# A change to a kernel

A Trainium2 kernel in Tile for eight cores. Each change is traced through the code before it is run; then its result is given, and at the end why.

## The inputs

From the reference program:

~~~python
kernel_name = 'mk_prb_d1_jaxref_r4_c44b06'
~~~

The reference program's inputs, by name, type and shape, before any split over the cores:

~~~text
L0_attn_x: bfloat16 [2, 2048, 256]
L0_attn_W_Q: bfloat16 [16, 64, 256]
L0_attn_b_Q: bfloat16 [16, 64]
L0_attn_W_K: bfloat16 [16, 64, 256]
L0_attn_b_K: bfloat16 [16, 64]
L0_attn_W_V: bfloat16 [16, 64, 256]
L0_attn_b_V: bfloat16 [16, 64]
L0_attn_W_O: bfloat16 [16, 256, 64]
L0_attn_b_O: bfloat16 [256]
L0_ffn_router_weight: bfloat16 [32, 256]
L0_ffn_e_score_correction_bias: bfloat16 [32]
L0_ffn_gate_up_proj: bfloat16 [32, 256, 256]
L0_ffn_down_proj: bfloat16 [32, 256, 128]
L0_ffn_shared_gate: bfloat16 [512, 256]
L0_ffn_shared_up: bfloat16 [512, 256]
L0_ffn_shared_down: bfloat16 [256, 512]
~~~

## The kernel

This version passes the check below.

~~~python
import numpy as np
import ml_dtypes
import concourse.bass as bass
import concourse.tile as tile
from concourse import mybir
from concourse.kernels.custom_comms.mesh import (
    tile_mesh_allgather_device,
    tile_mesh_alltoall_device,
    tile_mesh_reducescatter_device,
)
BF = mybir.dt.bfloat16
F32 = mybir.dt.float32
I32 = mybir.dt.int32
ALU = mybir.AluOpType
ACTF = mybir.ActivationFunctionType
AX = mybir.AxisListType
GROUPS = [list(range(8))]
ROW = 288
ONES2 = float(np.array([0x3F803F80], np.uint32).view(np.float32)[0])
def input_shard_spec():
    heads = ("core_b", "hbm")
    every = ("core_a", "core_b", "hbm")
    return {
        "L0_attn_W_Q": (heads, None, None),
        "L0_attn_W_K": (heads, None, None),
        "L0_attn_W_V": (heads, None, None),
        "L0_attn_b_Q": (heads, None),
        "L0_attn_b_K": (heads, None),
        "L0_ffn_gate_up_proj": (every, None, None),
        "L0_ffn_down_proj": (every, None, None),
    }
def _consts():
    bf = ml_dtypes.bfloat16
    p = np.arange(128)
    ident = np.eye(128)
    same = (p[:, None] // 64) == (p[None, :] // 64)
    tri = (same & (p[:, None] <= p[None, :])).astype(np.float32)
    e = p // 32
    pre = ((e[:, None] == e[None, :]) & (p[:, None] < p[None, :])).astype(np.float32)
    alle = (e[:, None] == e[None, :]).astype(np.float32)
    cbf = np.stack([ident, tri, pre, alle], axis=1).astype(bf)
    j = (p % 32) // 8
    r = p % 8
    base = r * 8 + j * 2
    cf = np.zeros((128, 28), np.float32)
    cf[:, 0] = base
    cf[:, 1] = base + 1
    cf[:, 2] = 4096 + p
    cf[:, 4:20] = (np.arange(16)[None, :] % 4) * 128 + p[:, None]
    for k in range(4):
        cf[:, 20 + k] = e == k
        cf[:, 24 + k] = -1.0 * (e == k)
    return cbf, cf
def kernel(tc: tile.TileContext, ins: dict, outs: list) -> None:
    nc = tc.nc
    out = outs[0]
    x = ins["L0_attn_x"]
    cbf_np, cf_np = _consts()
    cbf_d = nc.inline_tensor(cbf_np, name="cbf_const")
    cf_d = nc.inline_tensor(cf_np, name="cf_const")
    tab_mine = nc.dram_tensor("tab_mine", [512, ROW], BF)
    tab_all = nc.dram_tensor("tab_all", [4096, ROW], BF)
    part_d = nc.dram_tensor("part_d", [4096 + 128, 256], BF)
    rout_d = nc.dram_tensor("rout_d", [512, 256], BF)
    from contextlib import ExitStack
    ctx = ExitStack()
    sb = ctx.enter_context(tc.sbuf_pool(name="sb", bufs=1))
    wk = ctx.enter_context(tc.sbuf_pool(name="wk", bufs=2))
    pp = ctx.enter_context(tc.psum_pool(name="pp", bufs=1))
    ET = mybir.EngineType
    def ps_s():
        return pp.tile([128, 512], F32, name="ps_s", tag="s", bufs=5)
    def ps_r(dt=F32, n=512):
        return pp.tile([128, n], dt, name="ps_r", tag="r", bufs=3)
    ps_st = ps_mi = ps_r
    with ctx, nc.allow_non_contiguous_dma(reason="small loads"), tc.manual_schedule(
        engines={ET.PE, ET.Activation, ET.DVE, ET.Pool, ET.SP}
    ):
        def load_T(eng, name, src, rows, cols):
            t = sb.tile([128, cols // 128, rows], BF, name=name)
            eng.dma_start_transpose(out=t[:], in_=src)
            return t
        pid = nc.sync.partition_id()
        xf = x.rearrange("b t d -> (b t) d")
        xt = []
        for c in range(4):
            t = sb.tile([128, 4, 256], BF, name=f"xt{c}")
            nc.sync.dma_start(
                out=t[:],
                in_=xf[bass.ds(pid // 4 * 2048 + c * 512, 512), :].rearrange("(t p) d -> p t d", p=128),
            )
            xt.append(t)
        wkT = load_T(nc.scalar, "wkT", ins["L0_attn_W_K"].rearrange("h k d -> (h k) d"), 256, 256)
        wqT = load_T(nc.scalar, "wqT", ins["L0_attn_W_Q"].rearrange("h k d -> (h k) d"), 256, 256)
        wvT = load_T(nc.scalar, "wvT", ins["L0_attn_W_V"].rearrange("h k d -> (h k) d"), 256, 256)
        cb = sb.tile([128, 4, 128], BF, name="cb")
        nc.gpsimd.dma_start(out=cb[:], in_=cbf_d[:, :, :])
        ident, tri, pre_m, alle = cb[:, 0, :], cb[:, 1, :], cb[:, 2, :], cb[:, 3, :]
        bqk = sb.tile([128, 4], BF, name="bqk")
        nc.gpsimd.dma_start(out=bqk[:, 2:4], in_=ins["L0_attn_b_K"].rearrange("(a h) k -> (h k) a", a=2))
        nc.gpsimd.dma_start(out=bqk[:, 0:2], in_=ins["L0_attn_b_Q"].rearrange("(a h) k -> (h k) a", a=2))
        pidg = nc.gpsimd.partition_id()
        xo = sb.tile([128, 4, 256], BF, name="xo")
        for b in range(2):
            nc.sync.dma_start(
                out=xo[b * 64:(b + 1) * 64, :, :],
                in_=x[b, :, :].rearrange("(j r p) d -> r p j d", r=8, p=64)[bass.ds(pid, 1), :, :, :].rearrange("r p j d -> (r p) j d"),
            )
        cf = sb.tile([128, 28], F32, name="cf")
        nc.sync.dma_start(out=cf[:], in_=cf_d[:, :])
        eb = sb.tile([128, 32], BF, name="eb")
        nc.sync.dma_start(out=eb[:], in_=ins["L0_ffn_e_score_correction_bias"][:].unsqueeze(0).broadcast_to([128, 32]))
        rwT = load_T(nc.sync, "rwT", ins["L0_ffn_router_weight"][:, :], 32, 256)
        wo_n = sb.tile([128, 2, 16, 64], BF, name="wo_n")
        for dt_ in range(2):
            nc.sync.dma_start(
                out=wo_n[:, dt_, :, :],
                in_=ins["L0_attn_W_O"][:, dt_ * 128:(dt_ + 1) * 128, :].rearrange("h d k -> d h k"),
            )
        sgT = load_T(nc.sync, "sgT", ins["L0_ffn_shared_gate"][:, :], 512, 256)
        suT = load_T(nc.sync, "suT", ins["L0_ffn_shared_up"][:, :], 512, 256)
        sdT = load_T(nc.sync, "sdT", ins["L0_ffn_shared_down"][:, :], 256, 512)
        guT = load_T(nc.sync, "guT", ins["L0_ffn_gate_up_proj"].rearrange("e o h -> (e o) h"), 1024, 256)
        dnT = load_T(nc.sync, "dnT", ins["L0_ffn_down_proj"].rearrange("e h i -> (e h) i"), 1024, 128)
        woT = sb.tile([128, 8, 256], BF, name="woT")
        for dt_ in range(2):
            nc.sync.dma_start_transpose(
                out=woT[:, :, dt_ * 128:(dt_ + 1) * 128],
                in_=wo_n[:, dt_, :, :].rearrange("p h k -> p (h k)"),
            )
        bv = sb.tile([128, 8], BF, name="bv")
        nc.sync.dma_start(out=bv[:], in_=ins["L0_attn_b_V"].rearrange("(a h) k -> (h k) a", a=8))
        bo = sb.tile([128, 256], BF, name="bo")
        nc.sync.dma_start(out=bo[:], in_=ins["L0_attn_b_O"][:].unsqueeze(0).broadcast_to([128, 256]))
        wz = sb.tile([128, 512], BF, name="wz")
        nc.gpsimd.memset(wz[:], 0.0)
        def warm_pe(n, w=512):
            for _ in range(n):
                for k in range(2):
                    ps = ps_s()
                    nc.tensor.matmul(out=ps[:, 0:w], lhsT=wz[:, 0:128], rhs=wz[:, 0:w], start=True, stop=True)
        warm_pe(10)
        QA = [sb.tile([128, 2048], BF, name=f"QA{h}") for h in range(4)]
        KA = [sb.tile([128, 2048], BF, name=f"KA{h}") for h in range(4)]
        V = sb.tile([128, 16, 4, 65], BF, name="V")
        for h in range(4):
            lo = (1 - h % 2) * 64
            nc.vector.memset(QA[h][lo:lo + 64, :].bitcast(F32), 0.0)
            nc.gpsimd.memset(KA[h][lo:lo + 64, :].bitcast(F32), ONES2)
        mcols = [sb.tile([128, 128], BF, name=f"mcol{k}") for k in range(6)]
        for t in mcols:
            nc.gpsimd.memset(t[:], 0.0)
        nc.gpsimd.memset(V[:, :, :, 64:65], 1.0)
        zt = sb.tile([128, 256], BF, name="zt")
        nc.gpsimd.memset(zt[:], 0.0)
        nc.sync.dma_start(
            out=part_d[:, :].rearrange("(n p) c -> p n c", p=128),
            in_=zt[:].unsqueeze(1).broadcast_to([128, 33, 256]),
        )
        iota5 = sb.tile([128, 512], F32, name="iota5")
        nc.gpsimd.iota(iota5[:], [[1, 512]], base=0, channel_multiplier=0, allow_small_or_imprecise_dtypes=True)
        warm = sb.tile([128, 1], F32, name="warm")
        nc.vector.memset(warm[:], 1.0)
        eps = sb.tile([128, 1], F32, name="eps")
        nc.vector.memset(eps[:], 1e-5)
        nc.scalar.activation(out=warm[:], in_=warm[:], func=ACTF.Sqrt)
        bqf = sb.tile([128, 4], F32, name="bqf")
        bq8 = sb.tile([128, 2], F32, name="bq8")
        nc.gpsimd.tensor_copy(out=bqf[:], in_=bqk[:])
        nc.gpsimd.tensor_scalar(out=bq8[:], in0=bqf[:, 0:2], scalar1=0.125, scalar2=None, op0=ALU.mult)
        def ln_stats(src, nm):
            st = wk.tile([128, 4, 6], F32, name=f"st_{nm}", tag="lnst")
            mv = sb.tile([128, 4, 2], F32, name=f"mv_{nm}")
            for i in range(4):
                nc.vector.bn_stats(out=st[:, i, :], in_=src[:, i, :])
            for i in range(4):
                nc.vector.bn_aggr(out=mv[:, i, :], in_=st[:, i, :])
            rs = sb.tile([128, 4], F32, name=f"rs_{nm}")
            nc.scalar.activation(out=rs[:], in_=mv[:, :, 1], func=ACTF.Sqrt, bias=eps[:, 0:1])
            return mv, rs
        xnT = [sb.tile([128, 2, 512], BF, name=f"xnT{c}") for c in range(4)]
        def ln_chunk(c, mv, rs):
            nc.vector.reciprocal(out=rs[:], in_=rs[:])
            xn = wk.tile([128, 4, 256], BF, name="xn")
            for i in (3, 0, 1, 2):
                (nc.gpsimd if i == 3 else nc.vector).tensor_scalar(
                    out=xn[:, i, :], in0=xt[c][:, i, :], scalar1=mv[:, i, 0:1], scalar2=rs[:, i:i + 1],
                    op0=ALU.subtract, op1=ALU.mult,
                )
            pt = ps_st(BF, 1024)
            for dt_ in range(2):
                for i in range(4):
                    nc.tensor.transpose(
                        out=pt[:, dt_ * 512 + i * 128: dt_ * 512 + (i + 1) * 128],
                        in_=xn[:, i, dt_ * 128:(dt_ + 1) * 128], identity=ident,
                    )
            return pt
        def kq_mm(ps, wT, c, pr):
            for dt_ in range(2):
                nc.tensor.matmul(
                    out=ps, lhsT=wT[:, dt_, pr * 128:(pr + 1) * 128], rhs=xnT[c][:, dt_, :],
                    start=dt_ == 0, stop=dt_ == 1,
                )
        def k_evac(ps, c, pr):
            for par in range(2):
                rows = slice(par * 64, par * 64 + 64)
                nc.scalar.activation(
                    out=KA[2 * pr + par][rows, c * 512:(c + 1) * 512], in_=ps[rows], func=ACTF.Identity,
                    bias=bqf[rows, 2 + pr:3 + pr], scale=1.0,
                )
        def q_evac(ps, c, pr):
            for par in range(2):
                rows = slice(par * 64, par * 64 + 64)
                nc.scalar.activation(
                    out=QA[2 * pr + par][rows, c * 512:(c + 1) * 512], in_=ps[rows], func=ACTF.Identity,
                    bias=bq8[rows, pr:pr + 1], scale=0.125,
                )
        def k_pair(c, pr):
            ps = ps_mi()
            kq_mm(ps[:], wkT, c, pr)
            k_evac(ps[:], c, pr)
        def q_pair(c, pr):
            ps = ps_mi()
            kq_mm(ps[:], wqT, c, pr)
            q_evac(ps[:], c, pr)
        def v_half(c, hf, ps):
            for k in range(2):
                i = hf * 2 + k
                for dt_ in range(2):
                    nc.tensor.matmul(
                        out=ps[:, k * 256:(k + 1) * 256], lhsT=xnT[c][:, dt_, i * 128:(i + 1) * 128],
                        rhs=wvT[:, dt_, :], start=dt_ == 0, stop=dt_ == 1,
                    )
            nc.scalar.activation(
                out=V[:, c * 4 + hf * 2:c * 4 + hf * 2 + 2, :, 0:64],
                in_=ps.rearrange("p (t h k) -> p t h k", t=2, h=4), func=ACTF.Copy,
            )
        stages = [(c, pr) for c in range(4) for pr in range(2)]
        items = [(s, qt) for s in range(8) for qt in range(4)]
        NI = len(items)
        mxs = {}
        def unit(t, kc):
            s, qt = items[t]
            c, pr = stages[s]
            q0 = c * 512 + qt * 128
            if kc == 0:
                mxs[t] = wk.tile([128, 2, 4], F32, name="mx", bufs=6)
            ps = [ps_s(), ps_s()]
            for k in range(2):
                h = 2 * pr + (1 - k)
                rows = slice((1 - k) * 64, (1 - k) * 64 + 64)
                nc.tensor.matmul(
                    out=ps[k][:], lhsT=QA[h][rows, q0:q0 + 128], rhs=KA[h][rows, kc * 512:(kc + 1) * 512],
                    start=True, stop=True,
                )
            for k in range(2):
                nc.vector.tensor_reduce(out=mxs[t][:, k, kc:kc + 1], in_=ps[k][:], axis=AX.X, op=ALU.max)
        def fin_max(t):
            s, qt = items[t]
            c, pr = stages[s]
            q0 = c * 512 + qt * 128
            mc = mcols[t % 6]
            nc.vector.tensor_reduce(
                out=mc[:].rearrange("p (a b) -> p a b", a=2)[:, :, 0], in_=mxs[t][:], axis=AX.X, op=ALU.max, negate=True)
        def fin_pe(t):
            s, qt = items[t]
            c, pr = stages[s]
            q0 = c * 512 + qt * 128
            pt = ps_mi(BF, 128)
            nc.tensor.transpose(out=pt[:], in_=mcols[t % 6][:], identity=ident)
            nc.scalar.activation(out=QA[2 * pr][64:65, q0:q0 + 128], in_=pt[64:65, :], func=ACTF.Copy)
            nc.scalar.activation(out=QA[2 * pr + 1][0:1, q0:q0 + 128], in_=pt[0:1, :], func=ACTF.Copy)
        sts = {}
        avs = {}
        pts = {}
        Ons = {}
        def st_step(g):
            t, k = divmod(g, 8)
            s, qt = items[t]
            c, pr = stages[s]
            h = 2 * pr + k // 4
            q0 = c * 512 + qt * 128
            ps = ps_st()
            for m in range(4):
                kt = (k % 4) * 4 + m
                nc.tensor.matmul(
                    out=ps[:, m * 128:(m + 1) * 128], lhsT=KA[h][:, kt * 128:(kt + 1) * 128],
                    rhs=QA[h][:, q0:q0 + 128], start=True, stop=True,
                )
            pt = wk.tile([128, 512], BF, name="pt", bufs=12)
            nc.scalar.activation(out=pt[:], in_=ps[:], func=ACTF.Exp)
            pts[g] = pt
        def av_burst(j, steps=range(4)):
            t, par = divmod(j, 2)
            s, qt = items[t]
            c, pr = stages[s]
            h = 2 * pr + par
            if steps[0] == 0:
                avs[j] = ps_r(F32, 65)
            av = avs[j]
            for i in steps:
                pt = pts.pop(4 * j + i)
                for m in range(4):
                    kt = i * 4 + m
                    nc.tensor.matmul(
                        out=av[:], lhsT=pt[:, m * 128:(m + 1) * 128], rhs=V[:, kt, h, :],
                        start=kt == 0, stop=kt == 15,
                    )
            if steps[-1] == 3:
                av_fin(t, par, avs.pop(j))
        a2a_src = [sb.tile([128, 8, 64], BF, name=f"a2s{s}") for s in range(8)]
        a2a_dst = [sb.tile([128, 8, 64], BF, name=f"a2d{s}") for s in range(8)]
        avcs = {}
        def av_fin(t, par, av):
            s, qt = items[t]
            if par == 0:
                avcs[t] = wk.tile([128, 2, 65], F32, name="avc")
            avc = avcs[t]
            nc.scalar.activation(out=avc[:, par, :], in_=av[:], func=ACTF.Copy)
            if par == 0:
                return
            rl = wk.tile([128, 2], F32, name="rl")
            nc.vector.reciprocal(out=rl[:], in_=avc[:, :, 64])
            if qt == 0:
                Ons[s] = wk.tile([128, 4, 2, 64], BF, name="On")
            nc.gpsimd.tensor_tensor(
                out=Ons[s][:, qt, :, :], in0=avc[:, :, 0:64],
                in1=rl[:].unsqueeze(2).broadcast_to([128, 2, 64]), op=ALU.mult,
            )
        def a2a(s):
            pt = ps_mi(BF, 512)
            On = Ons.pop(s)
            for qt in range(4):
                nc.tensor.transpose(
                    out=pt[:, qt * 128:(qt + 1) * 128], in_=On[:, qt, :, :].rearrange("p a b -> p (a b)"), identity=ident)
            nc.scalar.activation(out=a2a_src[s][:].rearrange("p r t -> p (r t)"), in_=pt[:], func=ACTF.Copy)
            tile_mesh_alltoall_device(tc, a2a_dst[s][:], a2a_src[s][:], replica_groups=GROUPS)
        xnf = sb.tile([128, 4, 256], F32, name="xnf")
        tab = sb.tile([128, 4, ROW], BF, name="tab")
        xlo = sb.tile([128, 4, 256], BF, name="xlo")
        xoT = sb.tile([128, 2, 512], BF, name="xoT")
        xlT = sb.tile([128, 2, 512], BF, name="xlT")
        mr = sb.tile([128, 8, 16], BF, name="mr")
        pre = sb.tile([128, 4, 256], F32, name="pre")
        def own_ln():
            mv, rs = stat
            nc.vector.reciprocal(out=rs[:], in_=rs[:])
            for i in range(4):
                nc.vector.tensor_scalar(
                    out=xnf[:, i, :], in0=xo[:, i, :], scalar1=mv[:, i, 0:1], scalar2=rs[:, i:i + 1],
                    op0=ALU.subtract, op1=ALU.mult,
                )
            nc.gpsimd.tensor_copy(out=tab[:, :, 0:256], in_=xnf[:])
            nc.gpsimd.tensor_tensor(out=xlo[:], in0=xnf[:], in1=tab[:, :, 0:256], op=ALU.subtract)
        def own_T(src, dst):
            pt = ps_mi(BF, 1024)
            for dt_ in range(2):
                for i in range(4):
                    nc.tensor.transpose(
                        out=pt[:, dt_ * 512 + i * 128: dt_ * 512 + (i + 1) * 128],
                        in_=src[:, i, dt_ * 128:(dt_ + 1) * 128], identity=ident,
                    )
            nc.vector.tensor_copy(out=dst[:].rearrange("p a t -> p (a t)"), in_=pt[:])
        def router():
            plg = ps_mi(F32, 128)
            for i in range(4):
                n = 0
                for src in (xoT, xlT):
                    for dt_ in range(2):
                        nc.tensor.matmul(
                            out=plg[:, i * 32:(i + 1) * 32], lhsT=src[:, dt_, i * 128:(i + 1) * 128],
                            rhs=rwT[:, dt_, :], start=n == 0, stop=n == 3,
                        )
                        n += 1
            sc = sb.tile([128, 4, 32], F32, name="sc")
            nc.scalar.activation(out=sc[:].rearrange("p a b -> p (a b)"), in_=plg[:], func=ACTF.Exp, scale=-1.0)
            nc.vector.tensor_scalar(out=sc[:], in0=sc[:], scalar1=1.0, scalar2=None, op0=ALU.add)
            nc.vector.reciprocal(out=sc[:], in_=sc[:])
            scb = sb.tile([128, 4, 32], F32, name="scb")
            nc.vector.tensor_tensor(out=scb[:], in0=sc[:], in1=eb[:].unsqueeze(1).broadcast_to([128, 4, 32]), op=ALU.add)
            mx8 = sb.tile([128, 4, 8], F32, name="mx8")
            for i in range(4):
                nc.vector.max(out=mx8[:, i, :], in_=scb[:, i, :])
            msk = sb.tile([128, 4, 32], F32, name="msk")
            nc.vector.tensor_tensor(out=msk[:], in0=scb[:], in1=mx8[:, :, 7:8].broadcast_to([128, 4, 32]), op=ALU.is_ge)
            mk = sb.tile([128, 8, 4, 4], BF, name="mk")
            nc.vector.tensor_copy(out=mk[:], in_=msk[:].rearrange("p j (s e) -> p s j e", s=8))
            wt = sb.tile([128, 4, 32], F32, name="wt")
            nc.vector.tensor_tensor(out=wt[:], in0=sc[:], in1=msk[:], op=ALU.mult)
            wsum = sb.tile([128, 4], F32, name="wsum")
            nc.vector.tensor_reduce(out=wsum[:], in_=wt[:], axis=AX.X, op=ALU.add)
            nc.vector.tensor_scalar(out=wsum[:], in0=wsum[:], scalar1=1e-20, scalar2=None, op0=ALU.add)
            nc.vector.reciprocal(out=wsum[:], in_=wsum[:])
            nc.vector.tensor_scalar(out=wsum[:], in0=wsum[:], scalar1=2.5, scalar2=None, op0=ALU.mult)
            nc.vector.tensor_tensor(out=tab[:, :, 256:288], in0=wt[:], in1=wsum[:].unsqueeze(2).broadcast_to([128, 4, 32]), op=ALU.mult)
            tile_mesh_alltoall_device(tc, mr[:], mk[:].rearrange("p s j e -> p s (j e)"), replica_groups=GROUPS)
            nc.sync.dma_start(out=tab_mine[:, :].rearrange("(j p) f -> p j f", p=128), in_=tab[:])
            tile_mesh_allgather_device(tc, tab_all[:, :], tab_mine[:, :], replica_groups=GROUPS)
        hs = sb.tile([128, 4, 512], BF, name="hs")
        xb = sb.tile([128, 4, 256], F32, name="xb")
        sh = {}
        def sh_bias():
            bias_o = sb.tile([128, 256], F32, name="bias_o")
            bvb = sb.tile([128, 8, 128], BF, name="bvb")
            nc.gpsimd.tensor_copy(out=bvb[:], in_=bv[:].unsqueeze(2).broadcast_to([128, 8, 128]))
            ps = ps_mi(F32, 256)
            for k in range(8):
                nc.tensor.matmul(out=ps[:], lhsT=bvb[:, k, :], rhs=woT[:, k, :], start=k == 0, stop=k == 7)
            nc.vector.tensor_tensor(out=bias_o[:], in0=ps[:], in1=bo[:], op=ALU.add)
            nc.gpsimd.tensor_tensor(out=xb[:], in0=xo[:], in1=bias_o[:].unsqueeze(1).broadcast_to([128, 4, 256]), op=ALU.add)
        def sh_gate(si):
            pg = ps_mi()
            for dt_ in range(2):
                nc.tensor.matmul(out=pg[:], lhsT=sgT[:, dt_, si * 128:(si + 1) * 128], rhs=xoT[:, dt_, :], start=dt_ == 0, stop=dt_ == 1)
            th = wk.tile([128, 512], BF, name="th2")
            nc.scalar.activation(out=th[:], in_=pg[:], func=ACTF.Tanh, scale=0.5)
            a = wk.tile([128, 512], BF, name="sa", tag="eg2")
            nc.vector.scalar_tensor_tensor(out=a[:], in0=th[:], scalar=1.0, in1=pg[:], op0=ALU.add, op1=ALU.mult)
            sh[si] = a
        def sh_up(si):
            pu = ps_mi()
            for dt_ in range(2):
                nc.tensor.matmul(out=pu[:], lhsT=suT[:, dt_, si * 128:(si + 1) * 128], rhs=xoT[:, dt_, :], start=dt_ == 0, stop=dt_ == 1)
            nc.vector.tensor_tensor(out=hs[:, si, :], in0=sh.pop(si)[:], in1=pu[:], op=ALU.mult)
        def sh_down(i2):
            py = ps_mi()
            for k in range(2):
                i = i2 * 2 + k
                for si in range(4):
                    nc.tensor.matmul(out=py[:, k * 256:(k + 1) * 256], lhsT=hs[:, si, i * 128:(i + 1) * 128], rhs=sdT[:, si, :], start=si == 0, stop=si == 3)
            nc.vector.scalar_tensor_tensor(
                out=pre[:, i2 * 2:i2 * 2 + 2, :].rearrange("p a b -> p (a b)"), in0=py[:], scalar=0.5,
                in1=xb[:, i2 * 2:i2 * 2 + 2, :].rearrange("p a b -> p (a b)"), op0=ALU.mult, op1=ALU.add)
        idx_g = sb.tile([128, 16], I32, name="idx_g")
        idx_s = sb.tile([128, 16], I32, name="idx_s")
        ext = sb.tile([128, 2, 68], BF, name="ext")
        cnt = sb.tile([128, 2], BF, name="cnt")
        lsb = sb.tile([128, 128], BF, name="lsb")
        ge = sb.tile([128, 2, 2, 512], BF, name="ge")
        exm = sb.tile([128, 2, 4, 2, 68], BF, name="exm")
        r16 = sb.tile([128, 16, 68], F32, name="r16")
        def pos1():
            mperm = sb.tile([128, 4, 4, 8], BF, name="mperm")
            nc.vector.tensor_copy(out=mperm[:], in_=mr[:].rearrange("p r (j e) -> p e j r", e=4))
            pl = ps_mi(F32, 128)
            nc.tensor.matmul(out=pl[:], lhsT=tri, rhs=mperm[:].rearrange("p e j r -> p (e j r)"), start=True, stop=True)
            nc.vector.tensor_copy(out=lsb[:], in_=pl[:])
        def pos2():
            plt = ps_mi(BF, 128)
            nc.tensor.transpose(out=plt[:], in_=lsb[:], identity=ident)
            nc.vector.tensor_copy(out=ext[:, :, 0:64], in_=plt[:].rearrange("p (b t) -> p b t", b=2))
            nc.vector.tensor_copy(out=cnt[:], in_=ext[:, :, 63])
        def pos3():
            pT = ps_mi(F32, 4)
            nc.tensor.matmul(out=pT[:, 0:2], lhsT=pre_m, rhs=cnt[:], start=True, stop=True)
            nc.tensor.matmul(out=pT[:, 2:3], lhsT=alle, rhs=cnt[:, 0:1], start=True, stop=True)
            ts = sb.tile([128, 4], F32, name="ts")
            nc.vector.tensor_copy(out=ts[:, 0:3], in_=pT[:, 0:3])
            nc.vector.tensor_tensor(out=ts[:, 1:2], in0=ts[:, 1:2], in1=ts[:, 2:3], op=ALU.add)
            te = sb.tile([128, 2], F32, name="te")
            nc.vector.tensor_tensor(out=te[:], in0=ts[:, 0:2], in1=cnt[:], op=ALU.add)
            tse = sb.tile([128, 2, 2], F32, name="tse")
            nc.vector.tensor_scalar(out=tse[:, 0, :], in0=ts[:, 0:2], scalar1=512.0, scalar2=None, op0=ALU.min)
            nc.vector.tensor_scalar(out=tse[:, 1, :], in0=te[:], scalar1=512.0, scalar2=None, op0=ALU.min)
            nc.vector.tensor_copy(out=ext[:, :, 64], in_=tse[:, 0, :])
            nc.vector.tensor_tensor(out=ext[:, :, 65], in0=tse[:, 0, :], in1=ext[:, :, 64], op=ALU.subtract)
            nc.vector.tensor_copy(out=ext[:, :, 66], in_=cf[:, 0:2])
            nc.vector.memset(ext[:, :, 67:68], 1.0)
            for a in range(2):
                for b in range(2):
                    nc.vector.tensor_scalar(out=ge[:, a, b, :], in0=iota5[:], scalar1=tse[:, a, b:b + 1], scalar2=None, op0=ALU.is_ge)
        def pos4():
            for a in range(2):
                nc.vector.tensor_tensor(
                    out=exm[:, a, :, :, :].rearrange("p e b f -> p e (b f)"),
                    in0=ext[:].rearrange("p b f -> p (b f)").unsqueeze(1).broadcast_to([128, 4, 136]),
                    in1=cf[:, 20 + 4 * a:24 + 4 * a].unsqueeze(2).broadcast_to([128, 4, 136]), op=ALU.mult)
        def pos5(e):
            pr = ps_mi(F32, 272)
            for k in range(4):
                n = 0
                for a in range(2):
                    for b in range(2):
                        nc.tensor.matmul(
                            out=pr[:, k * 68:(k + 1) * 68], lhsT=ge[:, a, b, k * 128:(k + 1) * 128], rhs=exm[:, a, e, b, :],
                            start=n == 0, stop=n == 3,
                        )
                        n += 1
            nc.vector.tensor_copy(out=r16[:, e * 4:(e + 1) * 4, :].rearrange("p a b -> p (a b)"), in_=pr[:])
        def pos6():
            cl = sb.tile([128, 16], F32, name="cl")
            nc.vector.tensor_tensor(out=cl[:], in0=cf[:, 4:20], in1=r16[:, :, 64], op=ALU.subtract)
            nc.vector.tensor_tensor(out=cl[:], in0=cl[:], in1=r16[:, :, 65], op=ALU.subtract)
            cmp = sb.tile([128, 16, 64], BF, name="cmp")
            nc.vector.tensor_tensor(out=cmp[:], in0=r16[:, :, 0:64], in1=cl[:].unsqueeze(2).broadcast_to([128, 16, 64]), op=ALU.is_le)
            tok = sb.tile([128, 16], F32, name="tok")
            nc.vector.tensor_reduce(out=tok[:], in_=cmp[:], axis=AX.X, op=ALU.add)
            nc.vector.scalar_tensor_tensor(out=tok[:], in0=r16[:, :, 66], scalar=64.0, in1=tok[:], op0=ALU.mult, op1=ALU.add)
            nc.vector.tensor_tensor(out=tok[:], in0=tok[:], in1=r16[:, :, 67], op=ALU.mult)
            nc.vector.tensor_copy(out=idx_g[:], in_=tok[:])
            inv = sb.tile([128, 16], F32, name="inv")
            nc.vector.tensor_scalar(out=inv[:], in0=r16[:, :, 67], scalar1=-1.0, scalar2=1.0, op0=ALU.mult, op1=ALU.add)
            nc.vector.scalar_tensor_tensor(out=tok[:], in0=inv[:], scalar=cf[:, 2:3], in1=tok[:], op0=ALU.mult, op1=ALU.add)
            nc.vector.tensor_copy(out=idx_s[:], in_=tok[:])
        xes, wss, egs, eus = {}, {}, {}, {}
        def ex_gather(e):
            xe = wk.tile([128, 4, ROW], BF, name="xe")
            for k in range(4):
                ct = e * 4 + k
                nc.gpsimd.indirect_dma_start(
                    out=xe[:, k, :], out_offset=None, in_=tab_all[:, :],
                    in_offset=bass.IndirectOffsetOnAxis(ap=idx_g[:, ct:ct + 1].bitcast(mybir.dt.uint32), axis=0),
                )
            xes[e] = xe
        def ex_T(e):
            xe = xes[e]
            ws = wk.tile([128, 4], F32, name="ws")
            nc.gpsimd.tensor_scalar(
                out=ws[:].unsqueeze(2), in0=xe[:, :, bass.ds(256 + pidg * 4 + e, 1)], scalar1=0.5, scalar2=None, op0=ALU.mult,
            )
            wss[e] = ws
            xeT = wk.tile([128, 2, 512], BF, name="xeT")
            pt = ps_mi(BF, 1024)
            for dt_ in range(2):
                for k in range(4):
                    nc.tensor.transpose(
                        out=pt[:, dt_ * 512 + k * 128: dt_ * 512 + (k + 1) * 128],
                        in_=xe[:, k, dt_ * 128:(dt_ + 1) * 128], identity=ident,
                    )
            nc.vector.tensor_copy(out=xeT[:].rearrange("p a t -> p (a t)"), in_=pt[:])
            xes[e] = xeT
        def ex_gate(e):
            xeT = xes[e]
            pg = ps_mi()
            for dt_ in range(2):
                nc.tensor.matmul(out=pg[:], lhsT=guT[:, dt_, e * 256:e * 256 + 128], rhs=xeT[:, dt_, :], start=dt_ == 0, stop=dt_ == 1)
            g = wk.tile([128, 512], BF, name="eg2")
            nc.vector.tensor_scalar(out=g[:], in0=pg[:], scalar1=7.0, scalar2=None, op0=ALU.min)
            th = wk.tile([128, 512], BF, name="th2")
            nc.scalar.activation(out=th[:], in_=g[:], func=ACTF.Tanh, scale=0.5)
            egs[e] = (g, th)
        def ex_up(e):
            xeT = xes.pop(e)
            pu = ps_mi()
            for dt_ in range(2):
                nc.tensor.matmul(out=pu[:], lhsT=guT[:, dt_, e * 256 + 128:e * 256 + 256], rhs=xeT[:, dt_, :], start=dt_ == 0, stop=dt_ == 1)
            u = wk.tile([128, 512], BF, name="eu")
            nc.vector.tensor_scalar(out=u[:], in0=pu[:], scalar1=7.0, scalar2=-7.0, op0=ALU.min, op1=ALU.max)
            g, th = egs.pop(e)
            nc.vector.tensor_tensor(out=u[:], in0=u[:], in1=g[:], op=ALU.mult)
            hh = wk.tile([128, 512], BF, name="hh")
            nc.vector.scalar_tensor_tensor(out=hh[:], in0=th[:], scalar=1.0, in1=u[:], op0=ALU.add, op1=ALU.mult)
            eus[e] = hh
        def ex_down(e, k2):
            hh = eus[e]
            py = ps_mi()
            for k in range(2):
                kk = k2 * 2 + k
                nc.tensor.matmul(out=py[:, k * 256:(k + 1) * 256], lhsT=hh[:, kk * 128:(kk + 1) * 128], rhs=dnT[:, 0, e * 256:(e + 1) * 256], start=True, stop=True)
            for k in range(2):
                kk = k2 * 2 + k
                yw = wk.tile([128, 256], BF, name="yw", bufs=6)
                nc.scalar.activation(out=yw[:], in_=py[:, k * 256:(k + 1) * 256], func=ACTF.Copy, scale=wss[e][:, kk:kk + 1])
                ct = e * 4 + kk
                nc.gpsimd.indirect_dma_start(
                    out=part_d[:, :], out_offset=bass.IndirectOffsetOnAxis(ap=idx_s[:, ct:ct + 1].bitcast(mybir.dt.uint32), axis=0),
                    in_=yw[:], in_offset=None, compute_op=ALU.add,
                )
        rt = sb.tile([128, 4, 256], BF, name="rt")
        def routed_rs():
            tile_mesh_reducescatter_device(
                tc, rout_d[:, :], part_d[0:4096, :], "R (S n) c -> S n c", replica_groups=GROUPS,
            )
            nc.sync.dma_start(out=rt[:], in_=rout_d[:, :].rearrange("(j p) c -> p j c", p=128))
        def routed_add():
            nc.gpsimd.tensor_tensor(out=pre[:], in0=pre[:], in1=rt[:], op=ALU.add)
        def out_part(s):
            c, pr = stages[s]
            ps = ps_mi(F32, 256)
            for n in range(4):
                for b in range(2):
                    nc.tensor.matmul(
                        out=ps[b * 64:(b + 1) * 64, :], lhsT=a2a_dst[s][:, b * 4 + n, :],
                        rhs=woT[:, n * 2 + pr, :], start=n == 0, stop=n == 3,
                    )
            if pr == 0:
                nc.vector.tensor_tensor(out=pre[:, c, :], in0=ps[:], in1=pre[:, c, :], op=ALU.add)
                return
            fin = wk.tile([128, 256], BF, name="fin")
            nc.vector.tensor_tensor(out=fin[:], in0=ps[:], in1=pre[:, c, :], op=ALU.add)
            ev = wk.tile([128, 8, 256], BF, name="ev")
            tile_mesh_allgather_device(tc, ev[:], fin[:], "R p f -> S p R f", replica_groups=GROUPS)
            for b in range(2):
                (nc.sync if b else nc.scalar if c == 3 else nc.sync).dma_start(
                    out=out[b, c * 512:(c + 1) * 512, :].rearrange("(r p) d -> p r d", p=64),
                    in_=ev[b * 64:(b + 1) * 64, :, :],
                )
        bg = []
        bg += [(0, own_ln), (1, lambda: own_T(tab, xoT)), (1, lambda: own_T(xlo, xlT)), (1, router)]
        bg += [(2, lambda: q_pair(1, 0)), (2, lambda: q_pair(1, 1)), (2, sh_bias)]
        for si in range(4):
            bg += [(3, lambda si=si: sh_gate(si)), (3, lambda si=si: sh_up(si))]
        bg += [(3, lambda: sh_down(0)), (3, lambda: sh_down(1))]
        bg += [(4, lambda c=c, pr=pr: q_pair(c, pr)) for c in (2, 3) for pr in range(2)]
        bg += [(8, pos1), (8, pos2), (8, pos3), (8, pos4)]
        bg += [(9, lambda e=e: pos5(e)) for e in range(4)]
        bg += [(9, pos6), (9, lambda: ex_gather(0)), (9, lambda: ex_gather(1))]
        for e in range(4):
            t0 = 12 + 2 * e
            bg += [(t0, lambda e=e: ex_T(e)), (t0, lambda e=e: ex_gate(e)), (t0, lambda e=e: ex_up(e))]
            if e + 2 < 4:
                bg += [(t0, lambda e=e: ex_gather(e + 2))]
            bg += [(t0, lambda e=e: ex_down(e, 0)), (t0, lambda e=e: ex_down(e, 1))]
        bg += [(23, routed_rs)]
        bg += [(26, lambda: out_part(0)), (26, lambda: out_part(2)), (26, lambda: out_part(4)), (28, routed_add),
               (28, lambda: out_part(1)), (29, lambda: out_part(3)), (29, lambda: out_part(5)), (31, lambda: out_part(6))]
        bgq = list(bg)
        def xT_copy(c, pt):
            nc.vector.tensor_copy(out=xnT[c][:].rearrange("p a t -> p (a t)"), in_=pt[:])
        def kq(which, c, pr):
            ps = ps_r()
            kq_mm(ps[:], wkT if which == "k" else wqT, c, pr)
            (k_evac if which == "k" else q_evac)(ps[:], c, pr)
        st0 = ln_stats(xt[0], "c0")
        st1 = ln_stats(xt[1], "c1")
        T0 = ln_chunk(0, *st0)
        warm_pe(2)
        st2 = ln_stats(xt[2], "c2")
        xT_copy(0, T0)
        kq("k", 0, 0)
        kq("q", 0, 0)
        T1 = ln_chunk(1, *st1)
        warm_pe(2)
        st3 = ln_stats(xt[3], "c3")
        xT_copy(1, T1)
        kq("k", 1, 0)
        warm_pe(2)
        T2 = ln_chunk(2, *st2)
        xT_copy(2, T2)
        kq("k", 2, 0)
        warm_pe(2)
        T3 = ln_chunk(3, *st3)
        stat = ln_stats(xo, "o")
        xT_copy(3, T3)
        kq("k", 3, 0)
        units = [(t, kc) for t in range(NI) for kc in range(4)]
        units[0:8] = [(0, 0), (0, 1), (0, 2), (1, 0), (1, 1), (0, 3), (1, 2), (1, 3)]
        un = 0
        def emit_units(n):
            nonlocal un
            while un < min(n, len(units)):
                unit(*units[un])
                t_ = units[un][0]
                un += 1
                if sum(1 for u in units[:un] if u[0] == t_) == 4:
                    fin_max(t_)
        nc.scalar.activation(out=warm[:], in_=warm[:], func=ACTF.Exp)
        emit_units(8)
        early = [lambda c=c, hf=hf: v_half(c, hf, ps_r()[:]) for c in range(4) for hf in range(2)]
        early += [lambda: q_pair(0, 1)] + [lambda c=c: k_pair(c, 1) for c in range(4)]
        def slot(t):
            if early:
                early.pop(0)()
            elif bgq and bgq[0][0] <= t:
                bgq.pop(0)[1]()
        def st2(g):
            for q in (g, g + 1):
                if q < NI * 8:
                    st_step(q)
        fin_pe(0)
        NJ = NI * 2
        jd = 0
        for j in range(NJ):
            t, half = divmod(j, 2)
            last = j == NJ - 1
            st2(4 * j)
            if half == 0:
                slot(t)
            while jd < j - (2 if j < 3 else 0):
                av_burst(jd)
                jd += 1
            if half == 0 and t % 4 == 0 and t > 0:
                a2a(t // 4 - 1)
            if half == 1 and t + 1 < NI:
                fin_pe(t + 1)
            st2(4 * j + 2)
            slot(t)
            if t < 2:
                slot(t)
            emit_units(8 + 2 * (j + 1) if early or j < 4 else 4 * (t + 3) + 2 * (half + 1))
        av_burst(NJ - 1)
        assert un == len(units), un
        while bgq:
            bgq.pop(0)[1]()
        a2a(7)
        out_part(7)
~~~

## The check

Each version is built for the chip and then run in the instruction-level simulator with its race detector on. The run must end, and the outputs must be finite and agree with the reference within bounds. A version can fail by a data race, a semaphore race, a deadlock, NaN or inf, wrong values, a read of memory that it has not written, or a refusal by the build. The simulator fills memory that was never written with NaN and refuses most reads of bytes that still belong to an earlier tile. Tile gives a tile its slot at its first write; tiles of one tag take their slots in the order in which the code first writes them, while other ready work may be reordered; a deadlock over slots is found when the kernel is built.

## Change 1, to the kernel above

~~~diff
--- before.py
+++ after.py
@@ -400,9 +400,12 @@
         xb = sb.tile([128, 4, 256], F32, name="xb")
         sh = {}
         def sh_bias():
-            bias_o = sb.tile([128, 256], F32, name="bias_o")
             bvb = sb.tile([128, 8, 128], BF, name="bvb")
             nc.gpsimd.tensor_copy(out=bvb[:], in_=bv[:].unsqueeze(2).broadcast_to([128, 8, 128]))
+            sh["bvb"] = bvb
+        def sh_bias2():
+            bias_o = sb.tile([128, 256], F32, name="bias_o")
+            bvb = sh.pop("bvb")
             ps = ps_mi(F32, 256)
             for k in range(8):
                 nc.tensor.matmul(out=ps[:], lhsT=bvb[:, k, :], rhs=woT[:, k, :], start=k == 0, stop=k == 7)
@@ -596,25 +599,63 @@
                     in_=ev[b * 64:(b + 1) * 64, :, :],
                 )
         bg = []
-        bg += [(0, own_ln), (1, lambda: own_T(tab, xoT)), (1, lambda: own_T(xlo, xlT)), (1, router)]
-        bg += [(2, lambda: q_pair(1, 0)), (2, lambda: q_pair(1, 1)), (2, sh_bias)]
+        def at(j, f, *args):
+            bg.append((j, len(bg), lambda: f(*args)))
+        for c in range(4):
+            for hf in range(2):
+                at(c // 2, lambda c=c, hf=hf: v_half(c, hf, ps_r()[:]))
+        at(2, q_pair, 0, 1)
+        at(2, k_pair, 0, 1)
+        at(3, k_pair, 1, 1)
+        at(3, k_pair, 2, 1)
+        at(4, k_pair, 3, 1)
+        at(4, own_ln)
+        at(7, own_T, tab, xoT)
+        at(8, own_T, xlo, xlT)
+        at(9, router)
+        at(10, q_pair, 1, 0)
+        at(10, q_pair, 1, 1)
+        at(9, sh_bias)
+        at(12, sh_bias2)
         for si in range(4):
-            bg += [(3, lambda si=si: sh_gate(si)), (3, lambda si=si: sh_up(si))]
-        bg += [(3, lambda: sh_down(0)), (3, lambda: sh_down(1))]
-        bg += [(4, lambda c=c, pr=pr: q_pair(c, pr)) for c in (2, 3) for pr in range(2)]
-        bg += [(8, pos1), (8, pos2), (8, pos3), (8, pos4)]
-        bg += [(9, lambda e=e: pos5(e)) for e in range(4)]
-        bg += [(9, pos6), (9, lambda: ex_gather(0)), (9, lambda: ex_gather(1))]
+            at(11 + 2 * si, sh_gate, si)
+            at(12 + 2 * si, sh_up, si)
+        at(21, sh_down, 0)
+        at(23, sh_down, 1)
+        at(15, pos1)
+        at(16, pos2)
+        at(17, pos3)
+        at(18, pos4)
         for e in range(4):
-            t0 = 12 + 2 * e
-            bg += [(t0, lambda e=e: ex_T(e)), (t0, lambda e=e: ex_gate(e)), (t0, lambda e=e: ex_up(e))]
+            at(19 + e, pos5, e)
+        at(24, pos6)
+        at(25, ex_gather, 0)
+        at(26, ex_gather, 1)
+        at(24, q_pair, 2, 0)
+        at(25, q_pair, 2, 1)
+        at(38, q_pair, 3, 0)
+        at(40, q_pair, 3, 1)
+        for e in range(4):
+            j0 = 28 + 5 * e
+            at(j0, ex_T, e)
+            at(j0 + 1, ex_gate, e)
             if e + 2 < 4:
-                bg += [(t0, lambda e=e: ex_gather(e + 2))]
-            bg += [(t0, lambda e=e: ex_down(e, 0)), (t0, lambda e=e: ex_down(e, 1))]
-        bg += [(23, routed_rs)]
-        bg += [(26, lambda: out_part(0)), (26, lambda: out_part(2)), (26, lambda: out_part(4)), (28, routed_add),
-               (28, lambda: out_part(1)), (29, lambda: out_part(3)), (29, lambda: out_part(5)), (31, lambda: out_part(6))]
-        bgq = list(bg)
+                at(j0 + 1, ex_gather, e + 2)
+            at(j0 + 2, ex_up, e)
+            at(j0 + 4, ex_down, e, 0)
+            at(j0 + 5, ex_down, e, 1)
+        for s in range(7):
+            at(8 * (s + 1) + 2, a2a, s)
+        at(26, out_part, 0)
+        at(36, out_part, 2)
+        at(51, out_part, 4)
+        at(52, routed_rs)
+        at(58, routed_add)
+        at(59, out_part, 1)
+        at(60, out_part, 3)
+        at(61, out_part, 5)
+        at(63, out_part, 6)
+        bgq = sorted(bg)
         def xT_copy(c, pt):
             nc.vector.tensor_copy(out=xnT[c][:].rearrange("p a t -> p (a t)"), in_=pt[:])
         def kq(which, c, pr):
@@ -656,13 +697,9 @@
                     fin_max(t_)
         nc.scalar.activation(out=warm[:], in_=warm[:], func=ACTF.Exp)
         emit_units(8)
-        early = [lambda c=c, hf=hf: v_half(c, hf, ps_r()[:]) for c in range(4) for hf in range(2)]
-        early += [lambda: q_pair(0, 1)] + [lambda c=c: k_pair(c, 1) for c in range(4)]
-        def slot(t):
-            if early:
-                early.pop(0)()
-            elif bgq and bgq[0][0] <= t:
-                bgq.pop(0)[1]()
+        def slot(j):
+            if bgq and bgq[0][0] <= j:
+                bgq.pop(0)[2]()
         def st2(g):
             for q in (g, g + 1):
                 if q < NI * 8:
@@ -674,23 +711,21 @@
             t, half = divmod(j, 2)
             last = j == NJ - 1
             st2(4 * j)
-            if half == 0:
-                slot(t)
-            while jd < j - (2 if j < 3 else 0):
+            emit_units(8 + 2 * (j + 1))
+            if half == 1 and t + 1 < NI:
+                fin_pe(t + 1)
+            else:
+                slot(j)
+            st2(4 * j + 2)
+            while jd < j - (2 if j < 2 else 0):
                 av_burst(jd)
                 jd += 1
-            if half == 0 and t % 4 == 0 and t > 0:
-                a2a(t // 4 - 1)
-            if half == 1 and t + 1 < NI:
-                fin_pe(t + 1)
-            st2(4 * j + 2)
-            slot(t)
-            if t < 2:
-                slot(t)
-            emit_units(8 + 2 * (j + 1) if early or j < 4 else 4 * (t + 3) + 2 * (half + 1))
+            slot(j)
+            while bgq and j < 6 and bgq[0][0] <= j:
+                slot(j)
         av_burst(NJ - 1)
         assert un == len(units), un
         while bgq:
-            bgq.pop(0)[1]()
+            bgq.pop(0)[2]()
         a2a(7)
         out_part(7)
~~~

### Trace

1. Hunks in order.
- `sh_bias` split: `bvb` is built and stored in `sh["bvb"]`. `sh_bias2` pops it, runs the eight matmuls into a tag "r" PSUM tile, then writes `bias_o` and `xb`.
- The `bg` list is rebuilt by `at(j, f, *args)`, with keys now in units of j (0..63). The former `early` work and `a2a` move into it, and it is sorted.
- `early` is removed; `slot(j)` pops index 2.
- Main loop: `emit_units(8 + 2 * (j + 1))` moves up. On odd j, `fin_pe` takes the first slot's place. `av_burst` runs after the second `st2`, with a warm-up lag only for j<2. A drain loop runs for j<6, and the tail uses `[2]`. Tags touched by order only include "r", "s", "pt", "On", "xe", "eg2", "th2", "ws", "hh", "ev". No shapes change.

2. Python mechanics. Tuples are `(j, len(bg), lambda)`. `len(bg)` is unique, so the sort never compares lambdas. `lambda: f(*args)` binds in its own call of `at`, and the `v_half` lambda binds c and hf by default arguments. No use of `early` remains. `stat` is assigned before the main loop reaches `own_ln`. Key "bvb" cannot meet the integer keys `sh[si]`. This closes.

3. Pop schedule. Even j gives two slots, odd j one, and j<6 drains everything due.
- j=0: `v_half` for chunks 0 and 1. j=1: chunks 2 and 3. j=2: q(0,1), k(0,1). j=3: k(1,1), k(2,1). j=4: k(3,1), `own_ln`.
- j=7 and 8: `own_T` twice. 9: `router`. 10: `sh_bias`, q(1,0). 11: q(1,1). 12: `a2a(0)`, gate 0. 13: `sh_bias2`. 14: up 0, gate 1. 15: up 1. 16: gate 2, `pos1`. 17: up 2. 18: `pos2`, gate 3. 19: `pos3`. 20: up 3, `pos4`. 21: `a2a(1)`. 22: `pos5` 0 and 1. 23: `sh_down(0)`. 24: `pos5` 2 and 3. 25: `sh_down(1)`. 26: `pos6`, q(2,0). 27: gather 0. 28: q(2,1), gather 1. 29: `a2a(2)`. 30: `out_part(0)`, `ex_T(0)`.
- 31: gate 0. 32: gather 2, up 0. 33: down(0,0). 34: down(0,1), `ex_T(1)`. 35: gate 1. 36: gather 3, `a2a(3)`. 37: up 1. 38: `out_part(2)`, down(1,0). 39: q(3,0). 40: down(1,1), `ex_T(2)`. 41: gate 2. 42: q(3,1), up 2. 43: down(2,0). 44: `a2a(4)`, down(2,1). 45: `ex_T(3)`. 46: gate 3, up 3. 47 and 48: down(3,·). 50: `a2a(5)`. 51: `out_part(4)`. 52: `routed_rs`. 58: `a2a(6)`, `routed_add`. 59 to 61: `out_part` 1, 3, 5. 63: `out_part(6)`, because t+1=32 sends j=63 to the `else` slot.

4. Is V complete before the first `av_burst`? `while jd < j - (2 if j < 2 else 0)` gives nothing at j=0 and 1. At j=2 bursts 0 and 1 run. The last V halves were emitted at j=1 by the drain loop, and column 64 was set at the start. Closed.

5. Can the "pt" ring (12 slots) block? At j=0, 1 and 2 the steps 0..11 are all written before the j=2 bursts: exactly 12 live. Step 12 comes at j=3, and it reuses the slot whose readers are in burst 0, already written at j=2. Mid-run, at j=30, bursts through 28 have run and steps 116..123 are live: 8. The last trip is the same, and `av_burst(63)` follows the loop. The ring fits with no margin at j=2, but it needs no thirteenth slot.

6. Do units read Q and K before they are written? Up to and including trip j, unit indices below 10+2j are emitted, before that trip's slots.
- t=4 (heads 2 and 3) has indices 16..19. Indices 16 and 17 come at j=4 and read K chunks 0 and 1 (j=2, 3). Indices 18 and 19 come at j=5 and read chunks 2 and 3 (j=3, 4). Q(0,1) is at j=2.
- t=8, index 32, comes at j=12; q(1,0) was at 10. t=12, index 48, at j=20; q(1,1) at 11. t=16, index 64, at j=28; q(2,0) at 26. t=20, index 80, at j=36; q(2,1) at 28. t=24, index 96, at j=44; q(3,0) at 39. t=28, index 112, at j=52; q(3,1) at 42.

Every producer precedes its reader; the tightest are one trip (K chunk 1 at 3 against 4, chunk 3 at 4 against 5).

7. Does `fin_pe(t+1)` at j=2t+1 find its maximum? Indices below 4t+12 have been emitted and item t+1 ends at 4t+7, so `fin_max(t+1)` came first. The lead reaches item t+2 only, within the six `mcols` and six "mx" slots. `assert un == len(units)`: 10+2j reaches 128 at j=59. Closed.

8. "On" has two slots. On[s+2] is first written in burst 8(s+2)+1, run at j=8s+18, so it is enough that `a2a(s)` is written by 8s+17. Values: 12≤17, 21≤25, 29≤33, 36≤41, 44≤49, 50≤57. `a2a(6)` has no successor needing its slot. Completeness of On[s] needs burst 8s+7. A first slot at j sees bursts through j-2, and each key is at least 8s+10, so that is satisfied. No deadlock arises here.

9. Other rings under the new order.
- "xe": gather 2 (j=32) follows `ex_T(0)` (30), and gather 3 (36) follows `ex_T(1)` (34).
- "ws": `ex_T(2)` at 40 follows down(0,1) at 34. `ex_T(3)` at 45 follows down(1,1) at 40.
- "hh": up 2 at 42 follows down(0,1), and up 3 at 46 follows down(1,1).
- "eg2" and "th2": every gate is followed by its up before two later gates.
- Tag "r" has 3 slots: each tile is filled and drained inside one function, so no new first write precedes an old tile's last reader. Five "s" and three "r" banks still make eight.

10. `bvb` and `pre`. `bvb` is written at j=10 and read at 13. `xb` is written at 13 and read by `sh_down` at 23 and 25. All four `hs` slices exist by 20. `out_part(0)` at 30 adds to `pre` after both `sh_down` calls. `out_part(2)` and `out_part(4)` also follow. `routed_add` at 58 precedes `out_part(1)` at 59, and pr=0 parts precede pr=1 parts for every chunk. `out_part(6)` after `routed_add` only reorders a sum, and chunk 3's final part is `out_part(7)`, in the tail.

11. Routing chain: `router` 9, `pos1` 16, `pos2` 18, `pos3` 19, `pos4` 20, `pos5` through 24, `pos6` 26, gathers from 27. `routed_rs` at 52 follows the last scatter at 48. The scatters accumulate into `part_d`; the Trainium skill's DMA page warns that nothing in the chip holds an accumulate's bytes between its read and its write, so a wait is needed. The access dependencies on `part_d` still order the calls e=0..3, and the change adds no second writer.

12. Exchanges. Each `out_part(s)` follows its own `a2a(s)`: 30/12, 38/29, 51/44, 59/21, 60/36, 61/50, 63/58. Could cores disagree over order? The schedule depends on j alone and is the same on all eight. `a2a_dst[s]` is a separate buffer for each s. "ev" is still used in the order 1, 3, 5, 7. The handshakes inside the mesh helpers are left out, so no finding rests on them.

13. Correction sought: might a consumer in program order stand before its producer on an in-order queue? Steps 3 to 12 list each moved producer before its consumer, and slot releases always point backwards, so the waits form no cycle. Operands and engines are unchanged and the pools keep their sizes.

14. Weighing: no fault was found. The riskiest access is `av_burst(0)` at j=2 with all 12 "pt" slots live and V just finished. It is closed by the j<6 drain loop and by the bursts standing before step 12. The unseen helper code is the remaining doubt. The forecast is that the version passes.

Verdict before the run: it passes the check (chance of passing: 88 in 100).

### Result

The version passed the check.

## Why change 1 passed

A near version deadlocked:

~~~text
concourse.bass_interp.DeadlockException: Deadlock detected!
Tile pt_709 (needed by I-710, InstActivation from kernel.py::291) is waiting for a slot of tag 'pt' (without tag= or offset=, a tile's tag is its name) of pool 'wk' (bufs=12); all of that tag's slots are held by pt_524, pt_531, pt_557, pt_564, pt_589, pt_596, pt_620, pt_627, pt_658, pt_665, pt_690, pt_697.
Tile ps_r_735 (needed by I-736, InstMatmult from kernel.py::286) is waiting for a slot of tag 'r' of pool 'pp' (bufs=3); all of that tag's slots are held by ps_r_704, ps_r_711, ps_r_731.
If the tiles on a line above must be live at the same time, raise bufs= for their tag or give some of them another tag.
[cut]
~~~

From that version to this one:

~~~diff
--- before.py
+++ after.py
@@ -718,5 +718,5 @@
                 slot(j)
             st2(4 * j + 2)
-            while jd < j - (2 if j < 3 else 0):
+            while jd < j - (2 if j < 2 else 0):
                 av_burst(jd)
                 jd += 1
~~~

The likeliest break is the start-up of tag "pt" (`bufs=12`). Trips 0 to 2 write four tiles each: steps 0..11, all twelve slots. The line `while jd < j - (2 if j < 2 else 0):` emits bursts 0 and 1 at j=2, before step 12 is written at j=3, so each slot that step 12 or a later step takes is released by a burst already in the program.

With `j < 3` the test at j=2 is `jd < 0` and no burst runs. At j=3, `st2(4 * j)` writes steps 12 and 13. Step 12's Exp waits for a slot (pt_709, twelve holders). The two score tiles, ps_r_704 and ps_r_711, stay in "r"; `fin_pe(t + 1)` takes the third slot, ps_r_731 (the only "r" tile that the code writes between steps 13 and 14), and its Activation copies queue behind that Exp. `st2(4 * j + 2)` then needs ps_r_735, so its matmul stops TensorE ahead of burst 0, the first burst that would release a "pt" slot. The code and the message decide this.

The original kernel also has `j < 3` and writes steps 12 and 13 before burst 0, but there the bursts stand before `fin_pe` and the second `st2`, so burst 0 gets the third "r" slot. The Tile build found the cycle, so nothing reaches a chip.

The trace in hindsight. The forecast was right. Step 5 decided it: it counted steps 0..11 as exactly twelve live "pt" tiles and placed step 12 at j=3, after bursts 0 and 1 at j=2. Step 14 named the same place as the riskiest. The pop schedule, unit indices, "On" deadlines and ring orders were recounted against the code. Two reasons in the trace are wrong, though the conclusions drawn from them hold. Step 3 says that `out_part(6)` runs at j=63 because of the `else` slot, but the closing `slot(j)` of that trip would pop it as well. Step 9 says that each "r" tile is filled and drained inside one function: the tiles that `ln_chunk` fills before the loop are drained by `xT_copy`, and the near version shows that such pairing does not by itself keep "r" from blocking, since a drain can wait behind a stalled Exp. Step 12 left the handshakes inside the mesh helpers open; the pass settles that doubt for the simulator only.

To carry over. When consumer bursts are moved later in a software-pipelined loop, count the producer tiles written before the first burst against `bufs=`, and check whether anything placed ahead of that burst can take the last slot of the tag the burst itself needs.
